# A change to a kernel

A Trainium2 kernel in raw Bass. Each change is traced through the code before it is run; then its result is given, and at the end why.

## The inputs

From the reference program:

~~~python
kernel_name = 'mk_gnn_resnorm_d4_gnn_r32_eda0b3'
~~~

The reference program's inputs, by name, type and shape:

~~~text
x: float32 [3125, 64]
src: int32 [100000]
dst: int32 [100000]
edge_attr_16: float32 [100000, 16]
edge_attr_64: float32 [100000, 64]
edge_attr_9: float32 [100000, 9]
edge_type_64: int32 [100000]
edge_weight1: float32 [100000, 1]
L0_gnn_W_l: float32 [64, 64]
L0_gnn_b_l: float32 [64]
L0_gnn_W_r: float32 [64, 64]
L0_gnn_b_r: float32 [64]
L0_gnn_W_e: float32 [16, 64]
L0_gnn_att: float32 [4, 16]
L0_gnn_bias: float32 [64]
L0_gnn_gamma: float32 [64]
L0_gnn_beta: float32 [64]
L1_gnn_Wq: float32 [64, 128]
L1_gnn_Cqk: float32 [64, 9, 128]
L1_gnn_Cv: float32 [64, 9, 128]
L1_gnn_k_w1: float32 [64, 64]
L1_gnn_k_b1: float32 [64]
L1_gnn_k_w2: float32 [64, 128]
L1_gnn_k_b2: float32 [128]
L1_gnn_v_w1: float32 [64, 64]
L1_gnn_v_b1: float32 [64]
L1_gnn_v_w2: float32 [64, 128]
L1_gnn_v_b2: float32 [128]
L1_gnn_W_out: float32 [128, 64]
L1_gnn_W_self: float32 [64, 64]
L1_gnn_gamma: float32 [64]
L1_gnn_beta: float32 [64]
L2_gnn_Wq: float32 [64, 64]
L2_gnn_bq: float32 [64]
L2_gnn_Wk: float32 [64, 64]
L2_gnn_bk: float32 [64]
L2_gnn_Wv: float32 [64, 64]
L2_gnn_bv: float32 [64]
L2_gnn_Wo: float32 [64, 64]
L2_gnn_bo: float32 [64]
L2_gnn_Wf: float32 [64, 64]
L2_gnn_bf: float32 [64]
L2_gnn_gamma: float32 [64]
L2_gnn_beta: float32 [64]
L3_gnn_basis: float32 [64, 64, 64]
L3_gnn_comp: float32 [64, 64]
L3_gnn_bias: float32 [64]
L3_gnn_res_w: float32 [64, 64]
L3_gnn_res_b: float32 [64]
L3_gnn_gamma: float32 [64]
L3_gnn_beta: float32 [64]
~~~

## The kernel

This version passes the check below. Parts that the changes do not touch are left out, as marked.

~~~python
import concourse.bass as bass
from concourse import mybir
from contextlib import ExitStack
F32 = mybir.dt.float32
I32 = mybir.dt.int32
BF16 = mybir.dt.bfloat16
F32R = mybir.dt.float32r
ALU = mybir.AluOpType
ACT = mybir.ActivationFunctionType
AX = mybir.AxisListType
NODES, EDGES, D = 3125, 100000, 64
P = 128
# ... lines 13 to 16 left out
J = 784
NCH = J // C
EPAD = P * J
RELS = 64
SH = 9
# ... lines 22 to 27 left out
assert NP * K == NODES and NCH % 2 == 0 and EPAD >= EDGES
# ... lines 29 to 39 left out
def graph_kernel(nc, x, dst_shifted, src, ea16, ea64t, ea9, etype, ew, w64, we, cfix, w2, b1, b2, wout, vecs, basis,
# ... lines 41 to 60 left out
    with top:
# ... lines 62 to 88 left out
        def phase_semaphore(name):
            sem = nc.alloc_semaphore(unique(name))
# ... lines 91 to 105 left out
            def wait(self, back=0):
                self.eng.wait_ge(self.sem, self.base + (self.n - back))
# ... lines 108 to 110 left out
        def chunks(eng, step, peeled=2):
            for t in range(peeled):
                step(t, t // 2, t % 2, t == 0, False)
            with eng.Fori(peeled // 2, NCH // 2 - 1) as n:
                step(n * 2, n, 0, False, False)
                step(n * 2 + 1, n, 1, False, False)
            step(NCH - 2, NCH // 2 - 1, 0, False, False)
            step(NCH - 1, NCH // 2 - 1, 1, False, True)
        def wait(eng, sem, value):
            if not isinstance(value, int) or value > 0:
                eng.wait_ge(sem, value)
                if eng is nc.sync and not isinstance(value, int):
                    eng.sem_inc(parked, 1)
# ... lines 124 to 133 left out
        with ExitStack() as ctx:
# ... lines 135 to 156 left out
            with nc.Block() as block:
# ... lines 158 to 213 left out
                def _(v):
# ... lines 215 to 223 left out
                    for half in range(2):
                        ks = slice(13 * half, 13 * half + 13)
# ... lines 226 to 357 left out
        def project_relations():
            with ExitStack() as ctx:
# ... lines 360 to 380 left out
                with nc.Block() as block:
# ... lines 382 to 446 left out
                    def _(v):
                        for g, (k0, m) in enumerate(GROUPS):
                            v.wait_ge(t_copied, 2 * g + 2)
                            lo = XT2[64:128, k0 * P:(k0 + m) * P]
                            nc.vector.tensor_tensor(lo, PT[g % 2][64:128, 0:m * P], lo.bitcast(F32),
                                                    ALU.subtract).then_inc(t_split, 1)
                        for g in range(8):
                            v.wait_ge(rel_hi, g + 1)
                            nc.vector.tensor_tensor(WLO[:, :, 8 * g:8 * g + 8], by_relation(PO[g % 4]),
                                                    WHI[:, :, 8 * g:8 * g + 8].bitcast(F32),
                                                    ALU.subtract).then_inc(rel_lo, 1)
# ... lines 458 to 485 left out
        def before(n, b):
            return n - (1 - b)
        class Edges:
            def __init__(self, ctx, layer, tables, indices):
# ... lines 490 to 497 left out
                self.IDX = {n: self.pair(f"IDX_{n}", [P, C], I32) for n in indices}
                self.G = [self.pair(f"G{g}", [P, C, w]) for g, (_, w, _) in enumerate(tables)]
                self.MSG = sb("MSG", [P, R, 1 + C], F32, ctx)
                self.DEC = self.pair("DEC", [P, R, 1 + C])
                self.OUT = self.pair("OUT", [P, C, R + H])
                self.EX = self.pair("EX", [P, 2, H, C])
# ... lines 504 to 509 left out
                self.rows_in = [[self.sem(f"rows{g}_in{b}") for b in range(2)] for g in range(len(tables))]
# ... lines 511 to 514 left out
                if layer in (0, 2):
                    self.RAW = self.pair("RAW", [P, C, 64])
                    self.XI = self.pair("XI", [P, 64, 1 + C])
                    self.XE = self.pair("XE", [P, 64, 1 + C])
                    self.HOLD = self.pair("HOLD", [P, 64, 1 + C]) if layer == 0 else self.DEC
# ... lines 520 to 526 left out
            def pair(self, name, shape, dt=F32):
                return [sb(f"{name}{b}", shape, dt, self.ctx) for b in range(2)]
# ... lines 529 to 579 left out
            def gathers(self, pool):
                def step(t, n, b, first, last):
# ... lines 582 to 585 left out
                    for c in range(C):
                        for g, (tab, _, which) in enumerate(self.tables):
                            pool.indirect_dma_start(
                                out=self.G[g][b][:, c, :], out_offset=None, in_=tab,
                                in_offset=bass.IndirectOffsetOnAxis(ap=self.IDX[which][b][:, c:c + 1], axis=0),
# ... lines 591 to 599 left out
            def maxima(self, v, st, t, n, b, first):
# ... lines 601 to 610 left out
                st.do(nc_v.tensor_tensor(self.ARG[:, 0, :, :], MS[b][:, 0:H, 0:C], MS[b][:, 0:H, 1:1 + C],
                                         ALU.subtract))
                st.then(nc_v.tensor_tensor(self.ARG[:, 1, :, :], self.LG[:, :, 1:1 + C], MS[b][:, 0:H, 1:1 + C],
                                           ALU.subtract))
# ... lines 615 to 620 left out
            def sums(self, v, t, n, b, first, rows, weight=None):
# ... lines 622 to 626 left out
                if weight is None:
                    w = self.EX[b][:, 1, :, :].unsqueeze(2).to_broadcast([P, H, CH, C])
                    st.do(nc.vector.tensor_tensor(
                        self.MSG[:, 0:FE, 1:1 + C].rearrange("p (h c) j -> p h c j", c=CH),
                        rows.rearrange("p j (h c) -> p h c j", c=CH), w, ALU.mult))
                    st.do(nc.vector.tensor_copy(self.MSG[:, FE:R, 1:1 + C], self.EX[b][:, 1, :, :]))
                else:
                    st.do(nc.vector.tensor_tensor(self.MSG[:, :, 1:1 + C], rows.rearrange("p j f -> p f j"),
# ... lines 635 to 692 left out
            def drain_stores(self, act):
                for b in range(2):
                    wait(act, self.stored[b], NCH // 2 * 16)
        def edges_0(src_ap):
            with ExitStack() as ctx:
                e = Edges(ctx, 0, [(xl_tab, 64, "src")], {"src": src_ap})
                ATTR = e.pair("ATTR", [P, C, 16])
                ATTR_T = sb("ATTR_T", [P, P], F32, ctx)
                WE8 = sb("WE8", [P, C, 64], F32, ctx)
                EAT = e.pair("EAT", [P, 512])
                HT = e.pair("HT", [P, 2, 512])
                WKV = e.pair("WKV", [P, C, 256])
# ... lines 705 to 720 left out
                with nc.Block() as block:
                    @block.sync
                    def _(sp):
# ... lines 724 to 738 left out
                        def store_weights(t, n, b):
                            wait(sp, wkv_out, t * 4 + 4)
                            sp.dma_start(row_view(wkv_tab, t), WKV[b][:, :, :]).then_inc(wkv_stored[b], 16)
# ... lines 742 to 755 left out
                        for b in range(2):
                            store_weights(NCH - 2 + b, NCH // 2 - 1, b)
                        for b in range(2):
                            wait(sp, wkv_stored[b], NCH // 2 * 16)
                        wait(sp, spread_q_zeroed, NCH * 16)
# ... lines 761 to 812 left out
                    def _(act):
# ... lines 814 to 828 left out
                        def take_weights(t, n, b, early):
                            if not early:
                                wait(act, wkv_stored[b], n * 16)
                            for cc in range(4):
                                wait(act, wkv_done, t * 4 + (cc + 1))
                                nc.scalar.activation(WKV[b][:, 2 * cc:2 * cc + 2, :].rearrange("p c n -> p (c n)"),
# ... lines 835 to 849 left out
                    def _(v):
# ... lines 851 to 857 left out
                        nc.vector.tensor_tensor(B2LO[:, :], B2F[:, :], B2HI[:, :].bitcast(F32), ALU.subtract)\
# ... lines 859 to 896 left out
                            e.load_indices(sp, t, n, b, first)
                            e.load_spread(sp, t, n, b, first)
                        chunks(sp, step)
                    @block.gpsimd
                    def _(pool):
                        e.constants()
                        e.first_rows(pool, q2_tab)
                        e.gathers(pool)
                    @block.scalar
                    def _(act):
                        wait(act, e.ready, e.N_READY)
                        def step(t, n, b, first, last):
                            if first:
                                e.turn(act, t, n, b, True)
                            e.factors(act, t, n, b, first)
                            if not last:
                                e.turn(act, t + 1, n + b, 1 - b, False)
                            e.store_rows(act, t, n, b, first)
                        chunks(act, step)
                        e.drain_stores(act)
                    @block.vector
                    def _(v):
                        wait(v, e.ready, e.N_READY)
                        def scores(t, n, b, first):
                            st = Steps(v, e.a_steps, t * 3)
                            wait(v, e.rows_in[0][b], (n + 1) * (16 * C))
                            st.then(nc.vector.tensor_tensor(e.T1[:, :, :], e.G[0][b][:, :, 0:64],
                                                            e.XE[b][:, :, 1:1 + C].rearrange("p f j -> p j f"),
                                                            ALU.mult))
                            st.then(nc.vector.tensor_reduce(e.LG[:, :, 0:C].rearrange("p h j -> p j h"),
                                                            e.T1[:, :, :].rearrange("p j (h c) -> p j h c", c=CH),
                                                            AX.X, ALU.add))
                            st.then(nc.vector.tensor_scalar(e.LG[:, :, 0:C], e.LG[:, :, 0:C], 1.0 / D ** 0.5, -5.0,
                                                            ALU.mult, ALU.max))
                            if not first:
                                wait(v, e.exps_ready, t)
                            nc.vector.tensor_scalar(e.ARG[:, 1, :, :], e.LG[:, :, 0:C], 5.0, None, ALU.min)\
                              .then_inc(e.args_ready, 1)
                        def step(t, n, b, first, last):
                            e.expand(v, t, n, b, first)
                            scores(t, n, b, first)
                            e.sums(v, t, n, b, first, e.G[0][b][:, :, 64:128])
                        chunks(v, step)
        def edges_3():
            with ExitStack() as ctx:
                e = Edges(ctx, 3, [(rel_tab, 64, "rel")], {"rel": relidx})
                EW = sb("EW", [P, J], F32, ctx)
                ew_in = e.sem("ew_in")
                with nc.Block() as block:
                    @block.sync
                    def _(sp):
                        sp.dma_start(EW[:, :], ew).then_inc(ew_in, 16)
                        chunks(sp, lambda t, n, b, first, last: e.load_indices(sp, t, n, b, first))
                    @block.gpsimd
                    def _(pool):
                        e.constants()
                        e.gathers(pool)
                    @block.scalar
                    def _(act):
                        wait(act, e.ready, e.N_READY)
                        def step(t, n, b, first, last):
                            e.factors(act, t, n, b, first)
                            e.store_rows(act, t, n, b, first)
                        chunks(act, step)
                        e.drain_stores(act)
                    @block.vector
                    def _(v):
                        wait(v, e.ready, e.N_READY)
                        wait(v, ew_in, 16)
                        def step(t, n, b, first, last):
                            wait(v, e.rows_in[0][b], (n + 1) * (16 * C))
                            e.sums(v, t, n, b, first, e.G[0][b][:, :, :], EW[:, bass.ds(t * C, C)])
                        chunks(v, step)
        def edges_1(src_ap):
            with ExitStack() as ctx:
                e = Edges(ctx, 1, [(x1_tab, 64, "src")], {"src": src_ap})
                S9, WKV = e.pair("S9", [P, C, SH + 1]), e.pair("WKV", [P, C, 256])
                Q = e.pair("Q", [P, C, 128])
                FIRST_Q = sb("FIRST_Q", [P, 128], F32, ctx)
                SRC = sb("SRC", [P, J], I32, ctx)
# ... lines 977 to 985 stand in the diff
                RING = [e.bank(f"RING{i}") for i in range(4)]
                COLS = [e.bank(f"COLS{i}") for i in range(4)]
                xs_ready, staged, evacuated, split = (e.sem("xs_ready"), e.sem("staged"), e.sem("evacuated"),
                                                      e.sem("split"))
                col_done, col_used = e.sem("col_done"), e.sem("col_used")
                wkv_in, q_in = ([e.sem(f"{name}{b}") for b in range(2)] for name in ("wkv_in", "q_in"))
                first_q_in, q_steps, q_expanded = e.sem("first_q_in"), e.sem("q_steps"), e.sem("q_expanded")
                w_in, rounded, c_split = e.sem("w_in"), e.sem("rounded"), e.sem("c_split")
                src_in, here = e.sem("src_in"), e.sem("here")
                asked, weighted = e.sem("asked"), e.sem("weighted")
                def ring(h, k, b):
                    return (5 * h + k + 2 * b) % 4
                with nc.Block() as block:
                    @block.sync
                    def _(sp):
                        sp.dma_start(SRC[:, :], src_ap).then_inc(src_in, 16)
                        for ap, source in ((CF[:, 0:4, :], cfix[0:512, :].rearrange("(k p) n -> p k n", p=P)),
                                           (CF[0:64, 4, :], cfix[512:576, :]),
                                           (CF[64:128, 4, :], cfix[512:576, :])):
                            sp.dma_start(ap, source).then_inc(w_in, 16)
                        def step(t, n, b, first, last):
                            if not first:
                                wait(sp, xs_ready, (t - 1) * 2)
                            sp.dma_start(S9[b][:, :, :], row_view(ea9, t)).then_inc(e.attr_in[b], 16)
                            if not first:
                                wait(sp, col_used, t * 4 - 4)
                            sp.dma_start(WKV[b][:, :, :], row_view(wkv_tab, t)).then_inc(wkv_in[b], 16)
                            if not first:
                                wait(sp, q_expanded, t)
                                wait(sp, asked, t - 1)
                            sp.dma_start(Q[b][:, :, :], row_view(spread_q, t)).then_inc(q_in[b], 16)
                        chunks(sp, step)
                    @block.gpsimd
                    def _(pool):
                        e.constants()
                        pool.indirect_dma_start(out=FIRST_Q[:, :], out_offset=None, in_=q1_tab,
                                                in_offset=bass.IndirectOffsetOnAxis(ap=FIRST_DST[:, 0:1], axis=0))\
                            .then_inc(first_q_in, 16)
                        wait(pool, src_in, 16)
                        def ask(t, n, b):
                            wait(pool, wkv_in[b], (n + 1) * 16)
                            wait(pool, q_expanded, t + 1)
                            nc.gpsimd.tensor_tensor(WKV[b][:, :, 0:128], WKV[b][:, :, 0:128], Q[b][:, :, :], ALU.mult)\
                              .then_inc(asked, 1)
                        def messages(t, n, b):
                            wait(pool, e.exps_ready, t + 1)
                            wait(pool, col_used, t * 4 + 4)
                            wait(pool, e.scanned, t)
                            nc.gpsimd.tensor_tensor(
                                e.MSG[:, 0:128, 1:1 + C].rearrange("p (h c) j -> p h c j", c=CH),
                                RW[b][:, :, 128:256].rearrange("p j (h c) -> p h c j", c=CH),
                                e.EX[b][:, 1, :, :].unsqueeze(2).to_broadcast([P, 8, CH, C]), ALU.mult)\
                              .then_inc(weighted, 1)
                        def step(t, n, b, first, last):
                            if not first:
                                wait(pool, e.rows_in[0][b], n * (16 * C))
                                wait(pool, q_expanded, t - 1)
                            nc.gpsimd.tensor_copy(HERE[b][:, :], SRC[:, bass.ds(t * C, C)]).then_inc(here, 1)
                            nc.gpsimd.tensor_copy(SAME_HERE[b][:, :], SAME[:, bass.ds(t * C, C)]).then_inc(here, 1)
                            wait(pool, here, t * 2 + 2)
                            if not first:
                                wait(pool, xs_ready, (t - 1) * 2)
                            pool.sem_inc(parked, 1)
                            for col in range(C):
                                if col == 4 and (not isinstance(t, int) or t >= 4):
                                    messages(t - 4, n - 2, b)
                                pool.indirect_dma_start(
                                    out=e.G[0][b][:, col, :], out_offset=None, in_=x1_tab,
                                    in_offset=bass.IndirectOffsetOnAxis(ap=HERE[b][:, col:col + 1], axis=0),
                                ).then_inc(e.rows_in[0][b], 16)
                            if not first:
                                ask(t - 1, before(n, b), 1 - b)
                        chunks(pool, step, 4)
                        messages(NCH - 4, NCH // 2 - 2, 0)
                        ask(NCH - 1, NCH // 2 - 1, 1)
                        for t in range(NCH - 3, NCH):
                            messages(t, t // 2, t % 2)
                    @block.tensor
                    def _(pe):
                        wait(pe, c_split, 1)
                        def turn(t, b, h, k, first):
                            g = t * 2 + h
                            if k == 4:
                                holder_half, holder = g, 0
                            else:
                                holder_half, holder = g - 1, k + 1
                            if k == 4 or not (first and h == 0):
                                if holder < WHOLE:
                                    wait(pe, evacuated, holder_half * 5 + (holder + 1))
                                else:
                                    wait(pe, split, holder_half * (5 - WHOLE) + (holder - WHOLE + 1))
                            for c in range(4):
                                last = nc.tensor.transpose(
                                    RING[ring(h, k, b)][:, c * P:(c + 1) * P],
                                    XS[:, 4 * h + c, :, :].rearrange("p s f -> p (s f)")[:, k * P:(k + 1) * P],
                                    IDENT[:, :])
                            last.then_inc(staged, 1)
                        def column(t, b, h, c, first):
                            which = 2 * h + c // 2
                            if c == 0:
                                wait(pe, evacuated, t * 10 + (5 * h + WHOLE))
                            if c % 2 == 0 and not first:
                                wait(pe, col_used, t * 4 + (which - 3))
                            edges_ = slice(c * P, (c + 1) * P)
                            acc = COLS[which][:, (c % 2) * 256:(c % 2 + 1) * 256]
                            for k in range(WHOLE):
                                nc.tensor.matmul(acc, XF[h][:, k, edges_], CF[:, k, :], start=(k == 0), stop=False)
                            if c == 0:
                                wait(pe, split, (t * 2 + (h + 1)) * (5 - WHOLE))
# ... lines 1095 to 1104 stand in the diff
                            wait(pe, xs_ready, t * 2 + (h + 1))
                            turn(t, b, h, 0, first)
                            turn(t, b, h, 1, first)
                            column_before(0)
                            turn(t, b, h, 2, first)
                            turn(t, b, h, 3, first)
                            column_before(1)
                            turn(t, b, h, 4, first)
                            column_before(2)
                            column_before(3)
                        def step(t, n, b, first, last):
                            if first:
                                half_step(0, 0, 0, True, lambda c: None)
                            else:
                                half_step(t, b, 0, False,
                                          lambda c: column(t - 1, 1 - b, 1, c, isinstance(t, int) and t == 1))
                            half_step(t, b, 1, first, lambda c: column(t, b, 0, c, first))
                        chunks(pe, step)
                        for c in range(4):
                            column(NCH - 1, 1, 1, c, False)
                    @block.scalar
                    def _(act):
                        wait(act, e.ready, e.N_READY)
                        def evacuate(t, b, h, first):
                            if not first:
                                wait(act, col_done, t * 4 - (2 if h == 0 else 0))
                            for k in range(5):
                                wait(act, staged, t * 10 + (5 * h + k + 1))
                                nc.scalar.activation(XF[h][:, k, :] if k < WHOLE else XHI[h][:, k - WHOLE, :],
                                                     RING[ring(h, k, b)][:, :], ACT.Copy).then_inc(evacuated, 1)
                        def step(t, n, b, first, last):
                            evacuate(t, b, 0, first)
                            evacuate(t, b, 1, first)
                            if not isinstance(t, int) or t >= 2:
                                e.store_rows(act, t - 2, n - 1, b, isinstance(t, int) and t < 4)
                            if not first:
                                e.factors(act, t - 1, before(n, b), 1 - b, isinstance(t, int) and t == 1)
                        chunks(act, step, 4)
                        e.store_rows(act, NCH - 2, NCH // 2 - 1, 0, False)
                        e.factors(act, NCH - 1, NCH // 2 - 1, 1, False)
                        e.store_rows(act, NCH - 1, NCH // 2 - 1, 1, False)
                        e.drain_stores(act)
                    @block.vector
                    def _(v):
                        wait(v, e.ready, e.N_READY)
                        wait(v, w_in, 16 * 3)
                        nc.vector.tensor_copy(CHI[:, :, :], CF[:, WHOLE:5, :]).then_inc(rounded, 1)
                        wait(v, rounded, 1)
                        nc.vector.tensor_tensor(CLO[:, :, :], CF[:, WHOLE:5, :], CHI[:, :, :].bitcast(F32),
                                                ALU.subtract).then_inc(c_split, 1)
                        def outer(t, n, b, first, half):
                            if half == 0:
                                wait(v, e.rows_in[0][b], (n + 1) * (16 * C))
                                wait(v, e.attr_in[b], (n + 1) * 16)
                            if not first:
                                wait(v, staged, t * 10 - (5 if half == 0 else 0))
                            j = slice(4 * half, 4 * half + 4)
                            nc.vector.tensor_tensor(
                                XS[:, j, :, :],
                                e.G[0][b][:, j, :].unsqueeze(2).to_broadcast([P, 4, SH + 1, 64]),
                                S9[b][:, j, :].unsqueeze(3).to_broadcast([P, 4, SH + 1, 64]), ALU.mult)\
                              .then_inc(xs_ready, 1)
# ... lines 1167 to 1188 stand in the diff
                                wait(v, first_q_in, 16)
                            wait(v, q_in[b], (n + 1) * 16)
                            wait(v, here, t * 2 + 2)
                            row = FIRST_Q[:, :] if first else Q[1 - b][:, C - 1, :]
                            for j in range(C):
                                ins = nc.vector.scalar_tensor_tensor(out=Q[b][:, j, :], in0=row,
                                                                     scalar=SAME_HERE[b][:, j:j + 1],
                                                                     in1=Q[b][:, j, :], op0=ALU.mult, op1=ALU.add)
                                row = Q[b][:, j, :]
                                if j < C - 1:
                                    st.then(ins)
                            ins.then_inc(q_expanded, 1)
                        def logits(t, n, b, first):
                            st = Steps(v, e.a_steps, t * 6)
                            wait(v, col_used, (t + 1) * 4)
                            if not first:
                                wait(v, e.args_ready, t)
                            e.breaks(st, t)
                            st.do(nc.vector.tensor_reduce(e.LG[:, :, 1:1 + C].rearrange("p h j -> p j h"),
                                                          RW[b][:, :, 0:128].rearrange("p j (h c) -> p j h c", c=CH),
                                                          AX.X, ALU.add))
                            e.maxima(v, st, t, n, b, first)
                            assert st.n == 6, st.n
                        def sums(t, n, b, first):
                            st = Steps(v, e.b_steps, t * 2)
                            wait(v, e.decays_ready, t * 2 + 2)
                            wait(v, e.scanned, t)
                            st.do(nc.vector.tensor_copy(e.MSG[:, 128:136, 1:1 + C], e.EX[b][:, 1, :, :]))
                            st.do(nc.vector.tensor_copy(e.MSG[:, :, 0:1], SC[1 - b][:, :, C:C + 1]))
                            wait(v, weighted, t + 1)
                            st.wait()
                            if not first:
                                wait(v, e.copied_out, (t - 1) * 2)
                            flat = lambda ap: ap.rearrange("p r j -> p (r j)")
                            nc.vector.tensor_tensor_scan(flat(SC[b][:, :, :]), flat(e.DEC[b][:, :, :]),
                                                         flat(e.MSG[:, :, :]), 0.0, ALU.mult, ALU.add)\
                                .then_inc(e.scanned, 1)
                            wait(v, e.scanned, t + 1)
                        def step(t, n, b, first, last):
                            if first:
# ... lines 1229 to 1251 stand in the diff
            H, R, WD = HEADS[layer], SUMS[layer], ROW[layer]
            FE = H * CH
            has_weights = R > FE
            groups = H // 4
            GR = 64 + 4 * has_weights
            with ExitStack() as ctx:
                def s(name):
                    return phase_semaphore(name)
                def bank(name):
                    return ctx.enter_context(nc.psum_tensor(unique(name), [P, 512], F32))
                GN = sb("GN", [P, K, WD], F32, ctx)
                GC = sb("GC", [P, K, WD], F32, ctx)
                MX = sb("MX", [P, K, H], F32, ctx)
                Y = sb("Y", [P, K, 64], F32, ctx)
                SQ = sb("SQ", [P, K, 64], F32, ctx)
                AT = sb("AT", [P, K * P], F32, ctx)
                LROW = sb("LROW", [P, 3, GR], F32, ctx)
                CT = sb("CT", [P, 3, P], F32, ctx)
                CW = sb("CW", [P, 5, P], F32, ctx)
                CS = sb("CS", [P, 2, 1 + P], F32, ctx)
                CROW = sb("CROW", [P, WD], F32, ctx)
                SM = sb("SM", [P, 8, 64], F32, ctx)
                SN = sb("SN", [P, 6, K], F32, ctx)
                TP = [bank("TP0"), bank("TP1")]
                CP, CB, PB = bank("CP"), bank("CB"), bank("PB")
                PO = [bank("PO0"), bank("PO1")]
                dve, carried = s("dve"), s("carried")
                rows_in, carry_in, stored = s("rows_in"), s("carry_in"), s("stored")
                c_rows, c_tp, c_arg, c_exp, c_sum, c_back, c_row = (s("c_rows"), s("c_tp"), s("c_arg"), s("c_exp"),
                                                                    s("c_sum"), s("c_back"), s("c_row"))
                merge_arg, merge_exp, agg_ready, agg_t, agg_c, agg_mm, agg_add = (
                    s("merge_arg"), s("merge_exp"), s("agg_ready"), s("agg_t"), s("agg_c"), s("agg_mm"), s("agg_add"))
                bn_part, bn_sum, bn_var, bn_sd = s("bn_part"), s("bn_sum"), s("bn_var"), s("bn_sd")
                ln_var, ln_sd, gelu_in, gelu_out, done = s("ln_var"), s("ln_sd"), s("gelu_in"), s("gelu_out"), s("done")
                tab = carry_tabs[layer]
                project_agg = layer in (1, 2)
                units = GROUPS
                N = slice(0, NP)
                with nc.Block() as block:
                    @block.gpsimd
                    def _(pool):
                        for k in range(K):
                            pool.indirect_dma_start(
                                out=GN[N, k, :], out_offset=None, in_=scan_tabs[layer],
                                in_offset=bass.IndirectOffsetOnAxis(ap=END_AT[N, k:k + 1], axis=0),
                            ).then_inc(rows_in, 16)
                            if k == 12:
                                pool.wait_ge(carries_nulled, 16 * 4)
                                pool.wait_ge(c_row, groups)
                                pool.indirect_dma_start(
                                    out=tab, in_=CROW[:, :], in_offset=None,
                                    out_offset=bass.IndirectOffsetOnAxis(ap=CARRY_AT[:, 0:1], axis=0),
                                    bounds_check=NPAD - 1, oob_is_err=False).then_inc(carried, 16)
                    @block.sync
                    def _(sp):
                        sp.wait_ge(carried, 16)
                        sp.dma_start(GC[:, :, :], tab.rearrange("(p k) f -> p k f", k=K)).then_inc(carry_in, 16)
                        if layer == 3:
                            sp.wait_ge(done, 1)
                            sp.dma_start(out.rearrange("(p k) f -> p k f", k=K), X[N, :, :]).then_inc(stored, 16)
                            sp.wait_ge(stored, 16)
                    @block.tensor
                    def _(pe):
                        for g in range(groups):
                            pe.wait_ge(c_rows, g + 1)
                            for n in range(3):
                                last = nc.tensor.transpose(CP[0:GR, n * P:(n + 1) * P], LROW[:, n, :], IDENT[:, :])
                            last.then_inc(c_tp, 1)
                            pe.wait_ge(c_sum, g + 1)
                            nc.tensor.transpose(CB[:, 0:GR], CS[0:GR, 0, 0:P], IDENT[0:GR, 0:GR]).then_inc(c_back, 1)
                            nc.tensor.transpose(CB[:, P:P + GR], CS[0:GR, 1, 0:P], IDENT[0:GR, 0:GR])\
                              .then_inc(c_back, 1)
                        if project_agg:
                            weights = WO_T[:, :] if layer == 1 else wcol("Wo")
                            pe.wait_ge(agg_ready, 1)
                            for u, (k0, m) in enumerate(units):
                                if u >= 2:
                                    pe.wait_ge(agg_c, u - 1)
                                for c in range(m):
                                    last = nc.tensor.transpose(TP[u % 2][0:FE, c * P:c * P + NP],
# ... lines 1332 to 1372 left out
                    def _(v):
# ... lines 1374 to 1376 left out
                        for g in range(groups):
# ... lines 1378 to 1397 left out
                            st.do(tt(CW[0:GR, 1, 1:P], CW[0:GR, 0, 0:P - 1], CW[0:GR, 0, 1:P], ALU.subtract))
                            st.do(tt(CW[0:GR, 2, :], CT[0:GR, 1, :], CW[0:GR, 0, :], ALU.subtract))
# ... lines 1400 to 1419 left out
                        st.then(tt(GN[N, :, R:WD], GN[N, :, R:WD], MX[N, :, :], ALU.subtract))
                        tt(GC[N, :, R:WD], GC[N, :, R:WD], MX[N, :, :], ALU.subtract).then_inc(merge_arg, 1)
# ... lines 1422 to 1455 left out
                        def layer_norm(x_ap, turn):
                            st.then(nv.tensor_reduce(SN[N, 0, :], x_ap, AX.X, ALU.add))
                            st.then(nv.tensor_scalar(SN[N, 1, :], SN[N, 0, :], 1.0 / 64, None, ALU.mult))
                            st.then(tt(SQ[N, :, :], x_ap, SN[N, 1, :].unsqueeze(2).to_broadcast([NP, K, 64]),
                                       ALU.subtract))
# ... lines 1461 to 1473 left out
                        else:
# ... lines 1475 to 1478 left out
                            st.then(tt(Y[N, :, :], Y[N, :, :], over_nodes(SM[:, 2, :]), ALU.subtract))
# ... lines 1480 to 1527 left out
def kernel(**inputs):
# ... lines 1529 to 1533 left out
    def padded(v, rows):
        return np.concatenate([v, np.zeros((rows - v.shape[0],) + v.shape[1:], v.dtype)])
# ... lines 1536 to 1539 left out
    arrays = {
# ... lines 1541 to 1544 left out
        "ea64t": padded(a["edge_attr_64"], EPAD).reshape(P, NCH, C // 2, 2, 64).transpose(1, 3, 4, 2, 0)
                 .reshape(NCH, P, 4 * P),
# ... lines 1547 to 1571 left out
~~~

## The check

Each version is built for the chip and then run in the instruction-level simulator with its race detector on. The run must end, and the outputs must be finite and agree with the reference within bounds. A version can fail by a data race, a semaphore race, a deadlock, NaN or inf, wrong values, a read of memory that it has not written, or a refusal by the build. The simulator fills memory that was never written with NaN and refuses most reads of bytes that still belong to an earlier tile. The race detector takes semaphore waits and drains, with what follows from them, as order. Queue order serves between TensorE's matmuls and transposes, except in the row-tile case below; on another engine it does not order a compute instruction's write after an earlier compute instruction's read, whatever the distance. It also counts as data races, when nothing orders them, two engines on one PSUM bank and 32-partition quadrant, reads included; two matmuls from different row tiles of one tiling mode into one bank and quadrant; and two Pool instructions in which different Q7 cores both read or both write the same 16 partitions, the cores being counted from each operand's start partition. A wait on an engine's compute instruction covers its earlier compute instructions. Most reads of SBUF or PSUM bytes last written under another tensor's name are refused, padding included.

## Change 1, to the kernel above

~~~diff
--- before.py
+++ after.py
@@ -977,9 +977,9 @@
                 HERE = e.pair("HERE", [P, C], I32)
                 SAME_HERE = e.pair("SAME_HERE", [P, C])
                 XS = sb("XS", [P, C, SH + 1, 64], F32, ctx)
-                WHOLE = 3
+                WHOLE = 4
                 XF = e.pair("XF", [P, WHOLE, 512])
-                XHI, XLO = e.pair("XHI", [P, 5 - WHOLE, 512], F32R), e.pair("XLO", [P, 4 - WHOLE, 512], F32R)
+                XHI = e.pair("XHI", [P, 1, 512], F32R)
                 RW = e.pair("RW", [P, C, 256])
                 CF = sb("CF", [P, 5, 256], F32, ctx)
                 CHI, CLO = (sb(name, [P, 5 - WHOLE, 256], F32R, ctx) for name in ("CHI", "CLO"))
@@ -1095,10 +1095,7 @@
                             for k in range(5 - WHOLE):
                                 hi = XHI[h][:, k, edges_]
                                 nc.tensor.matmul(acc, hi, CHI[:, k, :], start=(WHOLE + k == 0), stop=False)
-                                last = nc.tensor.matmul(acc, hi, CLO[:, k, :], start=False, stop=(k == 4 - WHOLE))
-                                if k < 4 - WHOLE:
-                                    nc.tensor.matmul(acc, XLO[h][:, k, edges_], CHI[:, k, :], start=False,
-                                                     stop=False)
+                                last = nc.tensor.matmul(acc, hi, CLO[:, k, :], start=False, stop=True)
                             if c % 2 == 1:
                                 last.then_inc(col_done, 1)
                         def half_step(t, b, h, first, column_before):
@@ -1167,22 +1164,18 @@
                         def lows(t, b, h, first):
                             if not first:
                                 wait(v, col_done, t * 4 - (2 if h == 0 else 0))
-                            for k in range(WHOLE, 5):
-                                rows = slice(0, P) if k < 4 else slice(64, P)
-                                hi = XHI[h][rows, k - WHOLE, :]
-                                wait(v, evacuated, t * 10 + (5 * h + k + 1))
-                                nc.vector.tensor_tensor(XLO[h][:, k - WHOLE, :] if k < 4 else hi,
-                                                        RING[ring(h, k, b)][rows, :], hi.bitcast(F32),
-                                                        ALU.subtract).then_inc(split, 1)
-                        def products(t, n, b, half):
-                            if half == 0:
+                            hi = XHI[h][64:P, 0, :]
+                            wait(v, evacuated, t * 10 + (5 * h + 5))
+                            nc.vector.tensor_tensor(hi, RING[ring(h, 4, b)][64:P, :], hi.bitcast(F32),
+                                                    ALU.subtract).then_inc(split, 1)
+                        def product(t, n, b, which):
+                            if which == 0:
                                 wait(v, asked, t + 1)
-                            for which in (2 * half, 2 * half + 1):
-                                two = slice(2 * which, 2 * which + 2)
-                                wait(v, col_done, t * 4 + (which + 1))
-                                nc.vector.tensor_tensor(RW[b][:, two, :],
-                                                        COLS[which][:, :].rearrange("p (c n) -> p c n", c=2),
-                                                        WKV[b][:, two, :], ALU.mult).then_inc(col_used, 1)
+                            two = slice(2 * which, 2 * which + 2)
+                            wait(v, col_done, t * 4 + (which + 1))
+                            nc.vector.tensor_tensor(RW[b][:, two, :],
+                                                    COLS[which][:, :].rearrange("p (c n) -> p c n", c=2),
+                                                    WKV[b][:, two, :], ALU.mult).then_inc(col_used, 1)
                         def expand_q(t, n, b, first):
                             st = Steps(v, q_steps, t * (C - 1))
                             if first:
@@ -1229,23 +1222,28 @@
                                 for half in range(2):
                                     outer(0, 0, 0, True, half)
                                 expand_q(0, 0, 0, True)
+                            lows(t, b, 0, first)
+                            if not first:
+                                product(t - 1, before(n, b), 1 - b, 2)
                             if not last:
                                 outer(t + 1, n + b, 1 - b, False, 0)
-                            lows(t, b, 0, first)
-                            if not first:
-                                products(t - 1, before(n, b), 1 - b, 1)
+                            if not first:
+                                product(t - 1, before(n, b), 1 - b, 3)
                                 logits(t - 1, before(n, b), 1 - b, isinstance(t, int) and t == 1)
+                            if not last:
+                                expand_q(t + 1, n + b, 1 - b, False)
+                            lows(t, b, 1, first)
                             if not isinstance(t, int) or t >= 2:
                                 sums(t - 2, n - 1, b, isinstance(t, int) and t == 2)
+                            product(t, n, b, 0)
                             if not last:
-                                expand_q(t + 1, n + b, 1 - b, False)
                                 outer(t + 1, n + b, 1 - b, False, 1)
-                            lows(t, b, 1, first)
-                            products(t, n, b, 0)
+                            product(t, n, b, 1)
                         chunks(v, step, 4)
                         end = NCH - 1
                         sums(end - 1, NCH // 2 - 1, 0, False)
-                        products(end, NCH // 2 - 1, 1, 1)
+                        product(end, NCH // 2 - 1, 1, 2)
+                        product(end, NCH // 2 - 1, 1, 3)
                         logits(end, NCH // 2 - 1, 1, False)
                         sums(end, NCH // 2 - 1, 1, False)
         def finish_layer(layer):
~~~

### Trace

1. The hunks in order.
 - Hunk 1: `WHOLE` 3→4. `XF` is `[P,4,512]` per half, `XHI` is `[P,1,512]`, `XLO` is gone, and `CHI`/`CLO` become `[P,1,256]`.
 - Hunk 2: the split part of `column` loses the `XLO` matmul; `stop=True` sits on `hi·CLO`.
 - Hunk 3: `lows` makes one subtraction and one `split` increment per half. `products` becomes `product(which)` with one COLS bank each.
 - Hunk 4: the Vector order changes. `lows(t,0)` now leads, `outer` is interleaved with the products, and `expand_q` and `lows(t,1)` come ahead of `sums`.
 - Tail: two single `product` calls.

2. Space per partition. `XF` +4096 B, `XHI` −4096 B, `XLO` −4096 B, `CHI`+`CLO` −2048 B. The total shrinks. Does any name still use `XLO`? The matmul and the old `lows` line, both removed, are its only printed users.

3. Arithmetic. Chunks 0..3 use `XF[h][:, k, edges_]` against `CF[:, k, :]`, both fp32, with `start=(k == 0)`. `CF[:,0:4]` holds rows 0..511. Chunk 4 spans XS columns 512..639, slots 8 and 9. `CF` chunk 4 has rows 512..575 in both partition halves. `lows` replaces XHI partitions 64..127 with the residue while 0..63 stay rounded. So `hi·CHI + hi·CLO` gives (hi+lo)(CHI+CLO), provided slot 9 repeats slot 8, whose construction is left out but is not altered. Chunk 3 loses its rounding. `start=(WHOLE + k == 0)` is false, so the split matmuls accumulate. The odd column's `start` clears its neighbour's bits in the same bank, but that neighbour's group has already ended, and clearing touches bits only, as the Trainium skill's PSUM page says.

4. Operands of `lows`. `hi = XHI[h][64:P, 0, :]`, in0 is PSUM `RING[...][64:P, :]`, and out is `hi`. There is one PSUM input and one SBUF input, all starting at partition 64, so the two-SBUF-input hang of the Vector page does not arise. `product` reads PSUM `COLS` and SBUF `WKV`; this too is one of each.

5. RING counts. Transpose number 5g+k (g=2t+h) uses bank (5g+k)%4, so its previous user is 5(g−1)+(k+1) for k<4, and chunk 0 of the same half for k=4. Holders 1..3 are released by `evacuated ≥ 5(g−1)+holder+1`. Holder 4 is released by `split ≥ (g−1)·1+1`, the single increment of that half's `lows`. Is holder 3 now released too early? The new `lows` reads only `ring(h,4,b)`, so ScalarE alone reads chunk 3. Holder 4's ScalarE read precedes its `lows`, which waits `evacuated ≥ t*10 + (5*h + 5)`. No bank is shared unordered.

6. XF and XHI reuse. `column` waits `evacuated ≥ 10t+5h+4` at c=0, which covers XF chunks 0..3, then `split ≥ 2t+h+1`, which covers XHI. ScalarE overwrites them after `col_done ≥ 4t−2` (h=0) or 4t (h=1), which are the two increments of `column(t-1,h)` each. The in-place residue write precedes those matmuls, so it is ordered before the overwrite.

7. Vector at t=0. `outer(0,0)`, `outer(0,1)` and `expand_q(0)` come first. `lows(0,0)` waits `evacuated ≥ 5`: TensorE's first half stages five chunks with only `evacuated ≥ 1` before k=4, so it arrives. `outer(1,0)` waits staged 5. Pool's step 1 gathers need `xs_ready ≥ 0` and Pool's own `here ≥ 4`. `expand_q(1)` needs Q: SP waits `q_expanded ≥ 1`, `asked ≥ 0`, `col_used ≥ 0`. `lows(0,1)` waits evacuated 10: TensorE needs xs_ready 2 and split 1, both met. `product(0,0)` needs asked 1, from `ask(0)` in Pool step 1, which waits `q_expanded ≥ 1`. `product(0,1)` follows.

8. A middle trip, t=10. Can `lows(10,0)` block? It needs evacuated 105. TensorE in that half needs xs_ready 21 (from step 9), split 20 (`lows(9,1)`), and col_used 35 and 36 (`product(8,2)` and `(8,3)`, step 9). ScalarE must have finished step 9: `factors(8)` follows `logits(8)`, and `store_rows(7)` follows `sums(7)`, both in Vector step 9.
 `product(9,2)` needs col_done 39, and `product(9,3)` needs 40; both come from the same TensorE half and need no later Vector work. Between them `outer(11,0)` needs staged 105, which is met. Its S9 load needs xs_ready 20 and SP past step 10's `asked ≥ 9`. Its gathers need q_expanded 10 and xs_ready 20. All are met.

9. Is `expand_q(11)` too early? SP must pass WKV(11), which waits `col_used ≥ 40`: `product(9,3)` is already ahead of it on Vector. Q(11) waits q_expanded 11 and asked 10; `ask(9)` ends Pool step 10 and needs q_expanded 10. `here ≥ 24` comes at the start of Pool step 11. It also reads `Q[1-b]`'s last row from the same engine; Q(11)'s DMA followed `q_expanded ≥ 11`, so `q_in` carries that order.

10. Can `sums(8)`, now behind `lows(10,1)`, starve? `lows(10,1)` needs evacuated 110. That half wants xs_ready 22 (step 9), split 21, col_used 37 and 38 (`product(9,0)` and `(9,1)`), and col_done 40. None waits for `sums(8)`, because ScalarE evacuates both halves before `store_rows(8)`.
 `sums(8)` waits `weighted ≥ 9`, that is `messages(8)` in Pool step 12. Getting there needs q_expanded 11, xs_ready 22 and asked through `ask(10)` (q_expanded 11). The message needs exps_ready 9, col_used 36 and scanned 8. All precede it.

11. RW reuse. `product(10,0)` overwrites `RW[0]`, which `messages(8)` reads on Pool. Is that ordered? `wait(v, weighted, t + 1)` in `sums(8)` demands 9 just before `product(10,0)`. `product(9,2)` and `(9,3)` are covered by `sums(7)` in step 9. The same-engine read in `logits(8)` is covered by `wait(v, e.args_ready, t)` in `logits(9)`, whose value 9 is met by an increment after that reduction; the increment itself is left out.

12. COLS and XS. `product` keeps the order 0,1,2,3 per chunk, so `col_used ≥ 4t+which−3` still names the last read of that bank, and `col_done ≥ 4t+which+1` its writing. `outer(11,1)` waits staged 110, reached before `lows(10,1)` ended, so XS slots 4..7 have been read. `asked` is waited for at `which == 0` only; later products follow on the same engine.

13. Last trips. At t=NCH−1 `outer` and `expand_q` are skipped. `sums(NCH-3)` needs `messages(NCH-3)`, which follows `ask(NCH-1)`; that needs q_expanded NCH, given in step NCH−2. TensorE's trailing columns need split 2·NCH, from `lows(NCH-1,1)`, and col_used from products of NCH−2. The tail `sums(NCH-2)`, products 2 and 3, `logits`, `sums` then find their partners: `store_rows(NCH-3)` and `factors(NCH-2)` on ScalarE precede `sums(NCH-2)`'s needs.

14. Hidden waits inside `maxima`, `factors` and `store_rows` are left out, but the relative order of `logits(t-1)`, `sums(t-2)` and the next `logits(t)` is unchanged.

15. Forecast. Counts, bank releases and reuse all close, and no cycle appears. The riskiest new access is `product(t,0)` writing RW close after Pool's read; the `weighted` wait in `sums` closes it. The version is expected to pass.

Verdict before the run: it passes the check (chance of passing: 88 in 100).

### Result

The version passed the check. It also gave the right result on a Trainium2 chip.

## Why change 1 passed

A near version failed with a data race:

~~~text
RaceCondition: Single-core race (core 0)
WRITE(RW0) without proper synchronization with prior op READ(RW0) which is Pool instruction #975, but this WRITE is only synchronized with Pool instructions through #968.
Prior Instruction I-2543 :  PL TensorTensor wait:S[scanned_2]>=R[Pool_tmp_2535] out=[dt.float32@MSG_2_set+1:[[1224, 128], [9, 128], [1, 8]]] in=[dt.float32@RW0_set+128:[[2048, 128], [1, 128], [256, 8]], dt.float32@EX0_2_set+64:[[128, 128], [8, 8], [0, 16], [1, 8]]] op=AluOpType.mult  update:S[weighted]++1
[cut]
~~~

From that version to this one:

~~~diff
--- before.py
+++ after.py
@@ -1234,10 +1234,10 @@
                                 expand_q(t + 1, n + b, 1 - b, False)
                             lows(t, b, 1, first)
+                            if not isinstance(t, int) or t >= 2:
+                                sums(t - 2, n - 1, b, isinstance(t, int) and t == 2)
                             product(t, n, b, 0)
                             if not last:
                                 outer(t + 1, n + b, 1 - b, False, 1)
                             product(t, n, b, 1)
-                            if not isinstance(t, int) or t >= 2:
-                                sums(t - 2, n - 1, b, isinstance(t, int) and t == 2)
                         chunks(v, step, 4)
                         end = NCH - 1
~~~

The easiest place to break was the reuse of `RW[b]`. `product(t, n, b, 0)` on Vector overwrites the buffer that Pool's `messages(t - 2)` reads.

In this version `sums(t - 2, ...)` stands before that product. Its `wait(v, weighted, t + 1)`, called with t−2, asks for t−1 increments. `messages(t-2)` gives increment t−1, so its read has ended.

The near version put `sums` after both products. Its latest `weighted` wait is then the one in `sums(t-3)`, which asks for t−2. The product's own `wait(v, asked, t + 1)` reaches only `ask(t)`, at the end of Pool's step t+1, while `messages(t-2)` comes in step t+2, at `col == 4`.

The message names a Pool read of RW0, #975, with order only through #968. Likely #968 is that `ask`: two copies and four gathers follow it, which makes `messages` the seventh instruction. The Vector write is not named; likely it is `product(t,0)`.

The rule is the check's: semaphore waits and drains give order. Other counts hold too: one `split` increment per half matches `5 - WHOLE` = 1, and `holder` 4 alone waits on `split`. This version also gave the right result on the chip; the near one has no chip run shown.

The trace in hindsight. Step 11 decided it: `sums(8)` waits for `weighted` 9 just before `product(10,0)`, which is exactly the order the near version lost.

Step 8 is incomplete. `outer(11,0)` waits for all gathers of chunk 11, and columns 4 onward stand behind `messages(7)`, which also needs `exps_ready` 8, `col_used` 32 and `scanned` 7. These come from Vector and ScalarE work up to step 8, so the conclusion stands.

Steps 3, 11 and 14 leaned on left-out lines: the repeat of slot 8 in slot 9, the place of the `args_ready` increment, and the waits inside `maxima`, `factors` and `store_rows`. The pass shows that the last two held in this run.

To carry over. When Vector work is reordered around a buffer that Pool reads, find the wait that covers that Pool read and check, with the chunk number, that it still stands before the overwrite; a wait on an earlier Pool instruction, such as `asked` here, does not cover a later one.
